# A change to a kernel

A Trainium2 kernel in raw Bass. Each change is traced through the code before it is run; then its result is given, and at the end why.

## The inputs

The reference program's inputs, by name, type and shape:

~~~text
x: float32 [2, 64, 256]
ctx_1024: float32 [2, 1024, 256]
L0_xattn_wq: float32 [1024, 256]
L0_xattn_wk: float32 [256, 256]
L0_xattn_wv: float32 [256, 256]
L0_xattn_wo: float32 [256, 1024]
L0_xattn_q_norm_w: float32 [64]
L0_xattn_k_norm_w: float32 [64]
L0_attn_input_norm_w: float32 [256]
L0_attn_a_log: float32 [256]
L0_attn_c_out: float32 [256]
L0_attn_d_skip: float32 [256]
L0_attn_ff_norm_w: float32 [256]
L0_attn_ff_fc_w: float32 [512, 256]
L0_attn_ff_proj_w: float32 [256, 512]
L0_ffn_router_w: float32 [256, 8]
L0_ffn_router_b: float32 [8]
L0_ffn_W1: float32 [8, 256, 128]
L0_ffn_b1: float32 [8, 128]
L0_ffn_W2: float32 [8, 128, 256]
L0_ffn_b2: float32 [8, 256]
L1_xattn_Wq: float32 [256, 256]
L1_xattn_bq: float32 [256]
L1_xattn_Wk: float32 [256, 256]
L1_xattn_bk: float32 [256]
L1_xattn_Wv: float32 [256, 256]
L1_xattn_bv: float32 [256]
L1_xattn_Wo: float32 [256, 256]
L1_xattn_bo: float32 [256]
L1_attn_Wq: float32 [256, 256]
L1_attn_bq: float32 [256]
L1_attn_Wk: float32 [256, 256]
L1_attn_bk: float32 [256]
L1_attn_Wv: float32 [256, 256]
L1_attn_bv: float32 [256]
L1_attn_Wo: float32 [256, 256]
L1_attn_bo: float32 [256]
L1_ffn_gate_w: float32 [256, 16]
L1_ffn_gate_b: float32 [16]
L1_ffn_shared_wg: float32 [256, 128]
L1_ffn_shared_wu: float32 [256, 128]
L1_ffn_shared_wd: float32 [128, 256]
L1_ffn_experts_wg: float32 [16, 256, 128]
L1_ffn_experts_wu: float32 [16, 256, 128]
L1_ffn_experts_wd: float32 [16, 128, 256]
~~~

## The kernel

This version passes the check below. Parts that the changes do not touch are left out, as marked.

~~~python
from contextlib import ExitStack
import numpy as np
import concourse.bass as bass
from concourse import mybir
ALU = mybir.AluOpType
ACT = mybir.ActivationFunctionType
AX = mybir.AxisListType
F32 = mybir.dt.float32
F32R = mybir.dt.float32r
U32 = mybir.dt.uint32
P = 128
B, T, D = 2, 64, 256
KT = D // P
S = 1024
NKEY = S // P
NCTX = B * NKEY
CHUNK = 512
H0, HK0, D0 = 16, 4, 64
G0 = H0 // HK0
H1, D1 = 16, 16
GRP1 = P // (2 * D1)
TILES = B * H0 // 2
FF = 512
E0, F0 = 8, 128
# ... lines 25 to 35 stand in the diff
    return order.index(name) + 1
def offsets(fields):
    at, out = 0, {}
    for name, n in fields:
# ... lines 40 to 45 left out
def build(nc, t):
    with ExitStack() as ctx:
        known = {}
        def sem(name):
            if name not in known:
                known[name] = nc.alloc_semaphore(name=name)
            return known[name]
# ... lines 53 to 60 left out
        def new(name, shape, dt=F32):
            return place(name, shape, dt, region(4 * int(np.prod(shape[1:]))))
        r_ctx = region(4 * 2 * KT * B * S + 4 * 4 * KT * 512)
        ctx_hi = place("ctx_hi", [P, KT, B * S], F32R, r_ctx)
        ctx_lo = place("ctx_lo", [P, KT, B * S], F32R, r_ctx + 4 * KT * B * S)
        r_w = r_ctx + 8 * KT * B * S
        wkv_hi = [place(f"wkv_hi{l}", [P, KT, 512], F32R, r_w + l * 8 * KT * 512) for l in range(2)]
        wkv_lo = [place(f"wkv_lo{l}", [P, KT, 512], F32R, r_w + (2 * l + 1) * 4 * KT * 512) for l in range(2)]
# ... lines 69 to 73 left out
        kstack = place("kstack", [P, 4, B * S], F32R, r_k)
        wdn = place("wdn", [P, E1 + 1, D], F32, r_k)
        vals = new("vals", [P, NCTX, D])
        r_pt = region(4 * 4 * NKEY * 256)
        pt = place("pt", [P, 4, NKEY, 256], F32, r_pt)
        ctx_raw = place("ctx_raw", [P, 4, KT, CHUNK], F32, r_pt)
        wkv_raw = [place(f"wkv_raw{l}", [P, KT, 512], F32, r_pt + 4 * 4 * KT * CHUNK + l * 4 * KT * 512)
# ... lines 81 to 87 left out
        wq0 = place("wq0", [P, KT, H0 * D0], F32, r_p)
        qstack = [new(f"qstack_{x}", [P, B, H0, T], F32R) for x in ("hi", "lo")]
        rw0 = new("rw0", [P, KT, E0])
        b2 = new("b2", [P, D])
        wq1 = new("wq1", [P, KT, D])
# ... lines 93 to 107 stand in the diff
        xs = new("xs", [P, D])
        zn = new("zn", [P, D])
        zT = new("zT", [P, KT, P])
        wide = new("wide", [P, 1024])
        q_sb = place("q_sb", [P, H0, D0], F32, r_p + 4 * KT * H0 * D0)
        qdup0 = [place("qdup0_hi", [P, H0, 2, D0], F32R, r_p),
# ... lines 114 to 121 left out
        scratch = new("scratch", [P, D])
# ... lines 123 to 132 left out
        att_v = att_v_t[:]
        sm = new("sm", [P, 400])
        half = new("half", [P, 16])
        hid = place("hid", [P, 2, 2, P], F32, r_p)
# ... lines 137 to 146 stand in the diff
        def col(name, i):
            at = COL_AT[name][0] + i
            return cols[:, at:at + 1]
        def const(name):
            at, n = CONST_AT[name]
            return consts[:, at:at + n]
        ident = const("ident")
        small = {}
        def s_(name, n=1):
            if name not in small:
                small[name] = (sum(k for _, k in small.values()), n)
                assert sum(k for _, k in small.values()) <= 400
            at, n = small[name]
            return sm[:, at:at + n]
        def then(eng, ins, name, n=1):
            ins.then_inc(sem(name), 1)
            eng.wait_ge(sem(name), n)
        block = ctx.enter_context(nc.Block())
        def loaded(eng, name):
            eng.wait_ge(sem("dma_" + name), 16)
        @block.sync
        def _(sp):
# ... lines 169 to 183 stand in the diff
            load("wq1", wq1[:], t["wq1"])
            load("wo1", wo1[:], t["wo1"])
            load("gw1", gw1[:], t["gw1"])
            sp.wait_ge(sem("pv0"), 4)
            load("fc", fc[:], t["fc"])
# ... lines 189 to 191 left out
            sp.wait_ge(sem("kv_mm1"), NCTX)
# ... lines 193 to 195 left out
            sp.wait_ge(sem("score1"), TILES)
# ... lines 197 to 201 left out
        def _(pool):
            then(pool, pool.memset(half[:], -0.5), "half_set")
            def rsqrt(name, n=1):
                pool.wait_ge(sem("var"), nth(ROOTS, name))
                pool.tensor_tensor(s_(name + "_rs", n), s_(name + "_ve", n), half[:, 0:n],
                                   ALU.pow).then_inc(sem("root"), 1)
            def key_rsqrt(i):
                pool.wait_ge(sem("kvar"), i + 1)
                if i >= 2:
# ... lines 211 to 243 stand in the diff
                pe.wait_ge(sem(f"ksplit{l}"), i + 1)
                if i >= 2:
                    pe.wait_ge(sem(f"kstack{l}"), i - 1)
# ... lines 247 to 255 stand in the diff
                for k in range(KT):
                    mm = pe.transpose(dst_ps[:, k * P:(k + 1) * P], src[:, k * P:(k + 1) * P], ident)
                mm.then_inc(sem("turned"), 1)
            def q_turn(l, part, n):
                slot = 4 * part + n if l == 0 else part
# ... lines 261 to 267 stand in the diff
                                      src.bitcast(F32).rearrange("p x d -> p (x d)"), ident)
# ... lines 269 to 276 stand in the diff
                    pe.wait_ge(sem(f"exp{l}"), i - 1)
                h = 2 * r
                grp = h // 4
                for part in range(2):
                    for c in range(S // 512):
                        mm = pe.matmul(wide_ps[i % 2][:, c * 512:(c + 1) * 512],
# ... lines 283 to 285 left out
                mm.then_inc(sem(f"score{l}"), 1)
            def p_turn(l, i):
                pe.wait_ge(sem(f"norm{l}"), i + 1)
                for hf in range(2):
                    if i >= 1:
                        pe.wait_ge(sem(f"pt_{('even', 'odd')[hf]}{l}"), i)
                    elif l == 0:
                        pe.wait_ge(sem("kstack0"), NCTX)
                    else:
                        pe.wait_ge(sem("kstack1"), NCTX)
                    for j in range(4):
                        kt = 4 * hf + j
                        mm = pe.transpose(tr_ps[hf][:, j * P:(j + 1) * P],
                                          prob[:, i % 3, kt * P:(kt + 1) * P], ident)
                    mm.then_inc(sem(f"p_turn{l}"), 1)
            def pv(l, g):
# ... lines 302 to 305 left out
                elif g == 0:
                    pe.wait_ge(sem(f"v{l}"), NCTX)
                    pe.wait_ge(sem(f"kn{l}"), NCTX)
                b, hf = divmod(g, 2)
                for kt in range(NKEY):
                    v = vals[:, b * NKEY + kt, :]
                    if l == 0:
                        for j in range(2):
                            mm = pe.matmul(pv_ps[g % 2][64 * j:64 * j + 64, 0:256],
# ... lines 315 to 317 left out
                    else:
                        for j in range(4):
                            f = P * hf + 32 * j
                            mm = pe.matmul(pv_ps[g % 2][32 * j:32 * j + 32, 0:P], v[:, f:f + 32],
                                           pt[:, (2 * g + j // 2) % 4, kt, (j % 2) * P:(j % 2 + 1) * P],
                                           start=(kt == 0), stop=(kt == NKEY - 1))
                mm.then_inc(sem(f"pv{l}"), 1)
# ... lines 325 to 332 left out
            def linear(out, lhs, rhs, n):
                for k in range(n):
                    mm = pe.matmul(out, lhs(k), rhs(k), start=(k == 0), stop=(k == n - 1))
# ... lines 336 to 338 left out
            for i in range(2):
                kv_mm(0, i)
            pe.wait_ge(sem("kept"), nth(KEPT, "lnA"))
            loaded(pe, "wq0")
            for n in range(2):
# ... lines 344 to 356 stand in the diff
                if i >= 1:
                    k_turn(1, i - 1)
            pe.wait_ge(sem("pv_read0"), 4)
            loaded(pe, "wo0")
            linear(bank_a[:, 0:D], lambda k: oT[:, k].rearrange("p b t -> p (b t)"),
# ... lines 362 to 369 left out
            pe.wait_ge(sem("kept"), nth(KEPT, "n2"))
            loaded(pe, "fc")
            for j in range(FF // P):
                mm = linear(bank_b[:, j * P:(j + 1) * P], lambda k: fc[:, k, j * P:(j + 1) * P],
                            lambda k: zT[:, k, :], KT)
            mm.then_inc(sem("ff_h"), 1)
# ... lines 376 to 383 left out
            pe.wait_ge(sem("kept"), nth(KEPT, "lnC"))
# ... lines 385 to 388 left out
            for e in range(E0):
                mm = linear((bank_c, bank_d)[e // 4][:, (e % 4) * P:(e % 4 + 1) * P],
                            lambda k: w1[:, k, e * F0:(e + 1) * F0], lambda k: zT[:, k, :], KT)
                if e % 4 == 3:
                    mm.then_inc(sem("moe_h"), 1)
# ... lines 394 to 396 left out
            pe.transpose(bank_a[0:E0, 0:P], s_("route0", E0), ident).then_inc(sem("route_turn"), 1)
# ... lines 398 to 415 left out
            pe.wait_ge(sem("kept"), nth(KEPT, "lnD"))
# ... lines 417 to 429 left out
            pe.wait_ge(sem("kept"), nth(KEPT, "lnE"))
# ... lines 431 to 435 left out
            mm.then_inc(sem("att_qk"), 1)
# ... lines 437 to 439 left out
            linear(bank_a[:, 0:P], lambda k: wide[:, k * P:(k + 1) * P],
                   lambda k: wide[:, (2 + k) * P:(3 + k) * P], KT).then_inc(sem("att_s"), 1)
            pe.wait_ge(sem("att_p"), 1)
            pe.transpose(bank_c[:, 0:P], att_p, ident).then_inc(sem("att_p_turn"), 1)
# ... lines 444 to 447 left out
            mm.then_inc(sem("att_o"), 1)
# ... lines 449 to 452 left out
            pe.wait_ge(sem("kept"), nth(KEPT, "lnF"))
# ... lines 454 to 456 left out
            for n in range(E1 + 3):
                if n <= E1:
# ... lines 459 to 461 left out
                    for gu in range(2):
                        mm = linear(banks[n % 2][:, gu * P:(gu + 1) * P],
                                    lambda k: wgu[:, n, k, gu * F1:(gu + 1) * F1],
                                    lambda k: zT[:, k, :], KT)
                    mm.then_inc(sem("exp_gu"), 1)
                if n >= 2:
# ... lines 468 to 473 left out
                    pe.matmul(banks[2 + m % 2][:, 0:D], hid[:, m % 2, 1, :], wdn[:, m, :],
                              start=True, stop=True).then_inc(sem("exp_dn"), 1)
        @block.scalar
        def _(act):
            def v_copy(i):
# ... lines 479 to 509 stand in the diff
                               tr_ps[0][:].rearrange("p (k q) -> p k q", k=4),
                               ACT.Copy).then_inc(sem(f"pt_even{l}"), 1)
            def attention(l):
                for i in range(TILES + 2):
                    if i < TILES:
# ... lines 515 to 541 stand in the diff
            for e in range(E0):
# ... lines 543 to 550 stand in the diff
                act.activation(att_parts[:, n, :], bank_a[:, 0:P], func,
                               scale=scale).then_inc(sem("att_parts"), 1)
            act.wait_ge(sem("att_nmax"), 1)
            act.activation(att_e, att_theta, ACT.Exp, bias=s_("att_nmax"),
                           accum_out=s_("att_sum")).then_inc(sem("att_exp"), 1)
            act.wait_ge(sem("g_logit"), 1)
            act.activation(s_("g_tanh", E1), s_("g_logit", E1), ACT.Tanh, scale=0.5).then_inc(sem("g_tanh"), 1)
            for n in range(E1 + 1):
# ... lines 559 to 561 left out
                act.activation(hid[:, n % 2, 0, :], banks[n % 2][:, 0:P], ACT.Tanh,
                               scale=0.5).then_inc(sem("exp_tanh"), 1)
        @block.vector
        def _(dve):
            count = [0]
            def link(ins):
                count[0] += 1
                ins.then_inc(sem("dve_link"), 1)
                dve.wait_ge(sem("dve_link"), count[0])
            def layer_norm(name, src):
                link(dve.bn_stats(s_("bn", 6), src))
                link(dve.bn_aggr(s_(name + "_mv", 2), s_("bn", 6)))
                dve.tensor_scalar(s_(name + "_ve"), s_(name + "_mv", 2)[:, 1:2], LN_EPS, None,
                                  ALU.add).then_inc(sem("var"), 1)
                dve.wait_ge(sem("root"), nth(ROOTS, name))
                ins = dve.tensor_scalar(zn[:], src, s_(name + "_mv", 2)[:, 0:1], s_(name + "_rs"),
# ... lines 578 to 582 left out
            def rms(name, src, out, weight):
                link(dve.tensor_tensor_reduce(scratch[:], src, src, 1.0, 0.0, ALU.mult, ALU.add,
                                              s_(name + "_ss")))
                dve.tensor_scalar(s_(name + "_ve"), s_(name + "_ss"), 1.0 / D, RMS_EPS, ALU.mult,
                                  ALU.add).then_inc(sem("var"), 1)
                dve.wait_ge(sem("root"), nth(ROOTS, name))
                return dve.scalar_tensor_tensor(out, src, s_(name + "_rs"), weight, ALU.mult, ALU.mult)
            def keep_turned(name, ps):
# ... lines 591 to 611 stand in the diff
                                            AX.X, ALU.add), "kss", i + 1)
                if i >= 2:
# ... lines 614 to 648 stand in the diff
                dve.tensor_scalar(prob[:, i % 3], prob[:, i % 3], rsum[:, l, i:i + 1], None,
# ... lines 650 to 655 stand in the diff
                                tr_ps[1][:].rearrange("p (k q) -> p k q", k=4)
                                ).then_inc(sem(f"pt_odd{l}"), 1)
            def pv_read(l, g):
                dve.wait_ge(sem(f"pv{l}"), g + 1)
                b, hf = divmod(g, 2)
# ... lines 661 to 664 left out
                else:
                    link(dve.tensor_scalar(scratch[:, 0:T], pv_ps[g % 2][:, 0:T],
                                           const("pairmask")[:, 0:1], None, ALU.mult))
                    dve.scalar_tensor_tensor(oT[:, hf, b, :], pv_ps[g % 2][:, T:2 * T],
                                             const("pairmask")[:, 1:2], scratch[:, 0:T], ALU.mult,
                                             ALU.add).then_inc(sem("pv_read1"), 1)
# ... lines 671 to 688 left out
            def route(name, values, n, factor):
# ... lines 690 to 697 left out
                link(dve.tensor_scalar(s_(name + "_a", n), const("iota")[:, 0:n], at[:, 0:1], w[:, 0:1],
                                       ALU.is_equal, ALU.mult))
                link(dve.tensor_scalar(s_(name + "_b", n), const("iota")[:, 0:n], at[:, 1:2], w[:, 1:2],
                                       ALU.is_equal, ALU.mult))
# ... lines 702 to 746 stand in the diff
            rms("rmB", zn[:], normed, row("inw")).then_inc(sem("turn_in"), 1)
            PAD = T // 2
            then(dve, dve.memset(scan[:].rearrange("p i k b t -> p (i k b) t")[:, :, 0:PAD], 0.0), "scan_zero")
            dve.wait_ge(sem("decay"), 2)
            pw = s_("pow", 12)
# ... lines 752 to 754 left out
            dve.wait_ge(sem("turned"), nth(TURNS, "normed"))
            for k in range(KT):
                src = bank_c[:, k * P:(k + 1) * P].rearrange("p (b t) -> p b t", b=B)
                dve.tensor_copy(scan[:, 0, k, :, PAD:], src).then_inc(sem("scan"), 1)
                dve.tensor_scalar(skip[:, k], src, col("dskip", k), None, ALU.mult).then_inc(sem("skip"), 1)
            for s in range(6):
                for k in range(KT):
                    dve.wait_ge(sem("scan"), 2 * s + k + 1)
                    now, at = scan[:, s % 2, k], PAD - 2 ** s
                    dve.scalar_tensor_tensor(scan[:, (s + 1) % 2, k, :, PAD:], now[:, :, at:at + T],
                                             pw[:, 2 * s + k:2 * s + k + 1], now[:, :, PAD:],
                                             ALU.mult, ALU.add).then_inc(sem("scan"), 1)
            dve.wait_ge(sem("skip"), 2)
            for k in range(KT):
                dve.wait_ge(sem("scan"), 2 * 6 + k + 1)
                ins = dve.scalar_tensor_tensor(
# ... lines 771 to 807 stand in the diff
            for n in range(E0 // 2):
                dve.wait_ge(sem("moe_out"), n + 1)
                for j in range(2):
                    e = 2 * n + j
                    last = e == E0 - 1
                    link(dve.scalar_tensor_tensor(
# ... lines 814 to 831 stand in the diff
                    ps = (bank_a, bank_b)[part][:, n * P:(n + 1) * P].rearrange("p (b t) -> p b t", b=B)
                    for b in range(B):
                        ins = dve.tensor_tensor(
                            qstack[part][:, b, 4 * n:4 * n + 4, :],
                            ps[:, b].unsqueeze(1).to_broadcast([P, 4, T]),
                            const("headmask").unsqueeze(2).to_broadcast([P, 4, T]), ALU.mult)
                ins.then_inc(sem("q_stacked1"), 1)
# ... lines 839 to 843 left out
            for j in range(2 * KT):
                dve.tensor_scalar(wide[:, j * P:(j + 1) * P], bank_b[:, j * P:(j + 1) * P],
                                  col(("abq", "abk")[j // KT], j % KT), None,
                                  ALU.add).then_inc(sem("att_qk_sb"), 1)
# ... lines 848 to 854 left out
            dve.tensor_scalar(s_("att_nmax"), s_("att_max"), -1.0, None, ALU.mult).then_inc(sem("att_nmax"), 1)
            dve.wait_ge(sem("att_exp"), 1)
            link(dve.reciprocal(s_("att_rsum"), s_("att_sum")))
            dve.tensor_scalar(att_p, att_e, s_("att_rsum"), None, ALU.mult).then_inc(sem("att_p"), 1)
            dve.wait_ge(sem("att_p_turn"), 1)
            dve.tensor_copy(att_pT, bank_c[:, 0:P]).then_inc(sem("att_pT"), 1)
            dve.wait_ge(sem("att_o"), 1)
            dve.tensor_copy(zT[:].rearrange("p k n -> p (k n)"), bank_b[:, 0:D]).then_inc(sem("att_oT"), 1)
# ... lines 863 to 867 left out
            dve.tensor_tensor(s_("g_logit", E1), bank_b[:, 0:E1], row("gb"), ALU.add).then_inc(sem("g_logit"), 1)
# ... lines 869 to 872 left out
            for n in range(E1 + 3):
                if n <= E1:
# ... lines 875 to 879 left out
                    dve.tensor_tensor(hid[:, n % 2, 1, :], hid[:, n % 2, 0, :], banks[n % 2][:, P:2 * P],
                                      ALU.mult).then_inc(sem("exp_h"), 1)
                if n >= 2:
                    m = n - 2
                    dve.wait_ge(sem("exp_dn"), m + 1)
                    w = 0.5 if m == 0 else r1[:, m - 1:m]
# ... lines 886 to 892 stand in the diff
    a = {k: np.asarray(v) for k, v in inputs.items()}
    def by_rows(w):
        return w.reshape(-1, P, w.shape[-1]).transpose(1, 0, 2)
    L0, L1, A = "L0_xattn_", "L1_xattn_", "L1_attn_"
    ctxT = a["ctx_1024"].reshape(B * S, D).T.reshape(KT, P, 4, CHUNK).transpose(2, 1, 0, 3)
    wo0 = a[L0 + "wo"].T.reshape(2, 2, G0, D0, D).transpose(0, 2, 1, 3, 4).reshape(H0 * D0, D)
    eye = np.eye(P, dtype=np.float32)
# ... lines 900 to 906 stand in the diff
    }
# ... lines 908 to 914 stand in the diff
    on_p = lambda v: v.reshape(-1, P).T
    cols = {"alog": on_p(a["L0_attn_a_log"]), "cout": on_p(a["L0_attn_c_out"]),
            "dskip": on_p(a["L0_attn_d_skip"]), "b1": a["L0_ffn_b1"].T, "abq": on_p(a[A + "bq"]),
            "abk": on_p(a[A + "bk"])}
    arrays = {
# ... lines 920 to 931 left out
        "wq1": by_rows(a[L1 + "Wq"].T),
        "wo1": by_rows(a[L1 + "Wo"].T),
        "watt": np.stack([by_rows(a[A + n].T) for n in ("Wq", "Wk", "Wv", "Wo")], axis=1),
# ... lines 935 to 940 stand in the diff
    }
    nc = _bacc.Bacc("TRN2", target_bir_lowering=False, num_devices=1)
    fed, t = {}, {}
    for name, v in arrays.items():
        fed["in_" + name] = np.ascontiguousarray(v)
# ... lines 946 to 950 left out
~~~

## The check

Each version is built for the chip and then run in the instruction-level simulator with its race detector on. The run must end, and the outputs must be finite and agree with the reference within bounds. A version can fail by a data race, a semaphore race, a deadlock, NaN or inf, wrong values, a read of memory that it has not written, or a refusal by the build. The simulator fills memory that was never written with NaN and refuses most reads of bytes that still belong to an earlier tile.

## Change 1, to the kernel above

~~~diff
--- before.py
+++ after.py
@@ -25,11 +25,11 @@
 E1, F1 = 16, 128
 LN_EPS, RMS_EPS = 1e-5, 1e-6
 FAR = -1e30
-ROWS = [("qn", D0), ("kn", D0), ("inw", D), ("ffw", D), ("rb", E0), ("kv1b", 2 * D), ("bq1", D),
+ROWS = [("inw", D), ("ffw", D), ("rb", E0), ("kv1b", 2 * D), ("bq1", D),
         ("bo1", D), ("abv", D), ("abo", D), ("gb", E1)]
 COLS = [("alog", KT), ("cout", KT), ("dskip", KT), ("b1", E0), ("abq", KT), ("abk", KT)]
 CONSTS = [("ident", P), ("headmask", GRP1), ("pairmask", 2), ("theta0", P), ("iota", E1)]
-ROOTS = ["lnA", "q0", "lnB", "rmB", "rmC", "lnC", "lnD", "lnE", "lnF"]
+ROOTS = ["lnA", "lnB", "rmB", "rmC", "lnC", "lnD", "lnE", "lnF"]
 KEPT = ["lnA", "n2", "lnC", "lnD", "lnE", "lnF"]
 TURNS = ["lnA", "normed", "scan_out", "n2", "lnC", "lnD", "lnE", "lnF"]
 def nth(order, name):
@@ -93,15 +93,15 @@
         wo1 = new("wo1", [P, KT, D])
         gw1 = new("gw1", [P, KT, E1])
         rows = new("rows", [P, NROW])
+        qk_w = new("qk_w", [P, 3, D0])
         cols = new("cols", [P, NCOL])
         consts = new("consts", [P, NCONST])
-        ksp = new("ksp", [P, 2, 4, 2, 64], F32R)
-        kn = new("kn", [P, 2, D])
+        ksp = new("ksp", [P, 3, 4, 2, 64], F32R)
+        kn = new("kn", [P, 3, D])
         ksq = new("ksq", [P, 2, D])
         kss = new("kss", [P, 2, 4])
         kvar = new("kvar", [P, 2, 4])
         krs = new("krs", [P, 2, 4])
-        mx = new("mx", [P, 2, TILES])
         nmx = new("nmx", [P, 2, TILES])
         sums = new("sums", [P, 2, TILES])
         rsum = new("rsum", [P, 2, TILES])
@@ -137,10 +137,14 @@
         assert top[0] <= nc.sbuf_usable_end, (top[0], nc.sbuf_usable_end)
         banks = [ctx.enter_context(nc.psum_tensor(f"bank{i}", [P, 512], F32)) for i in range(4)]
         wide_ps = [ctx.enter_context(nc.psum_tensor(f"wide{i}", [P, 1024], F32)) for i in range(2)]
-        kv_ps, tr_ps = banks[0:2], banks[2:4]
+        tr_ps = banks[2:4]
         pv_ps = banks[0:2]
         W0, W1_ = wide_ps[0], wide_ps[1]
         bank_a, bank_b, bank_c, bank_d = W0[:, 0:512], W0[:, 512:1024], W1_[:, 0:512], W1_[:, 512:1024]
+        def kv_bank(l, i):
+            return banks[i % 4] if l == 0 else banks[i % 2]
+        def turn_bank(l, i):
+            return (bank_a, bank_b)[i % 2] if l == 0 else banks[2 + i % 2][:]
         def row(name):
             at, n = ROW_AT[name]
             return rows[:, at:at + n]
@@ -169,15 +173,17 @@
             def load(name, dst, src):
                 sp.dma_start(dst, src).then_inc(sem("dma_" + name), 16)
             load("x", xs[:], t["x"])
-            load("consts", consts[:], t["consts"])
             load("wkv0", wkv_raw[0][:], t["wkv0"])
             load("ctx0", ctx_raw[:, 0], t["ctxT"][0])
+            load("consts", consts[:], t["consts"])
+            load("ctx1", ctx_raw[:, 1], t["ctxT"][1])
             load("wq0", wq0[:], t["wq0"])
-            load("rows", rows[:], t["rows"].partition_broadcast(P))
-            for c in range(1, 4):
-                load(f"ctx{c}", ctx_raw[:, c], t["ctxT"][c])
+            load("qk_w", qk_w[:, 0:2], t["qk_rows"].partition_broadcast(P))
+            load("ctx2", ctx_raw[:, 2], t["ctxT"][2])
+            load("ctx3", ctx_raw[:, 3], t["ctxT"][3])
             load("wkv1", wkv_raw[1][:], t["wkv1"])
             load("cols", cols[:], t["cols"])
+            load("rows", rows[:], t["rows"].partition_broadcast(P))
             load("wo0", wo0[:], t["wo0"])
             load("rw0", rw0[:], t["rw0"])
             load("b2", b2[0:E0, :], t["b2"])
@@ -211,33 +217,74 @@
                     pool.wait_ge(sem("kn0"), i - 1)
                 pool.tensor_tensor(krs[:, i % 2], kvar[:, i % 2], half[:, 0:4],
                                    ALU.pow).then_inc(sem("krs"), 1)
+            def ctx_lo_part(c):
+                c, hf = divmod(c, 2)
+                pool.wait_ge(sem("ctx_hi"), c + 1)
+                n = CHUNK // 2
+                sl = slice(c * CHUNK + hf * n, c * CHUNK + (hf + 1) * n)
+                pool.tensor_tensor(ctx_lo[:, :, sl], ctx_raw[:, c, :, hf * n:(hf + 1) * n],
+                                   ctx_hi[:, :, sl].bitcast(F32), ALU.subtract).then_inc(sem("ctx_lo_pool"), 1)
             rsqrt("lnA")
             key_rsqrt(0)
             key_rsqrt(1)
+            ctx_lo_part(4)
             key_rsqrt(2)
-            rsqrt("q0", 16)
-            for i in range(3, NCTX):
+            key_rsqrt(3)
+            ctx_lo_part(5)
+            key_rsqrt(4)
+            pool.wait_ge(sem("q_var"), 1)
+            for n in range(4):
+                pool.tensor_tensor(s_("q0_rs", 16)[:, 4 * n:4 * n + 4], s_("q0_ve", 16)[:, 4 * n:4 * n + 4],
+                                   half[:, 0:4], ALU.pow).then_inc(sem("q_root"), 1)
+                key_rsqrt(5 + n)
+            ctx_lo_part(6)
+            key_rsqrt(9)
+            ctx_lo_part(7)
+            for i in range(10, NCTX):
                 key_rsqrt(i)
-            for name in ("lnB", "rmB", "rmC", "lnC", "lnD", "lnE", "lnF"):
-                rsqrt(name)
+            pool.wait_ge(sem("wkv_split1"), 1)
+            pool.tensor_tensor(wkv_lo[1][:], wkv_raw[1][:], wkv_hi[1][:].bitcast(F32),
+                               ALU.subtract).then_inc(sem("wkv_split1"), 1)
+            def key_lo(i):
+                pool.wait_ge(sem("khi1"), i + 1)
+                pool.tensor_tensor(ksp[:, i % 3, :, 1, :], kn[:, i % 3].rearrange("p (h d) -> p h d", h=4),
+                                   ksp[:, i % 3, :, 0, :].bitcast(F32), ALU.subtract
+                                   ).then_inc(sem("ksplit1"), 1)
+            rsqrt("lnB")
+            rsqrt("rmB")
+            key_lo(0)
+            rsqrt("rmC")
+            for i in (1, 2, 3):
+                key_lo(i)
+            rsqrt("lnC")
+            for i in range(4, 12):
+                key_lo(i)
+            rsqrt("lnD")
+            for i in range(12, 16):
+                key_lo(i)
+            rsqrt("lnE")
+            rsqrt("lnF")
         @block.tensor
         def _(pe):
             def kv_mm(l, i):
                 c = i // 4
-                if i % 4 == 0 and l == 0:
-                    pe.wait_ge(sem("ctx_split"), 2 * (c + 1))
+                if i % 4 == 0 and l == 0 and c < 2:
+                    pe.wait_ge(sem("ctx_lo_dve"), c + 1)
+                if i % 2 == 0 and l == 0 and c >= 2:
+                    pe.wait_ge(sem("ctx_lo_pool"), i // 2 - 3)
                 if i == 0:
                     pe.wait_ge(sem(f"wkv_split{l}"), 2)
-                if i >= 2:
-                    pe.wait_ge(sem(f"kn{l}"), i - 1)
-                    pe.wait_ge(sem(f"v{l}"), i - 1)
+                ring = (4, 2)[l]
+                if i >= ring:
+                    pe.wait_ge(sem(f"kn{l}"), i - ring + 1)
+                    pe.wait_ge(sem(f"v{l}"), i - ring + 1)
                 elif l == 1:
                     pe.wait_ge(sem("pv_read0"), 4)
                 sl = slice(i * P, (i + 1) * P)
                 parts = [(ctx_hi, wkv_hi[l]), (ctx_lo, wkv_hi[l]), (ctx_hi, wkv_lo[l])]
                 for n, (a, w) in enumerate(parts):
                     for k in range(KT):
-                        mm = pe.matmul(kv_ps[i % 2][:], a[:, k, sl], w[:, k, :],
+                        mm = pe.matmul(kv_bank(l, i)[:], a[:, k, sl], w[:, k, :],
                                        start=(n == 0 and k == 0), stop=(n == 2 and k == KT - 1))
                 mm.then_inc(sem(f"kv_mm{l}"), 1)
             def k_turn(l, i):
@@ -247,9 +294,11 @@
                 elif l == 1:
                     pe.wait_ge(sem("pt_odd0"), TILES)
                     pe.wait_ge(sem("pt_even0"), TILES)
+                elif i == 0:
+                    pe.wait_ge(sem("kept"), nth(KEPT, "lnA"))
                 for h in range(4):
-                    mm = pe.transpose(tr_ps[i % 2][:, h * P:(h + 1) * P],
-                                      ksp[:, i % 2, h].bitcast(F32), ident)
+                    mm = pe.transpose(turn_bank(l, i)[:, h * P:(h + 1) * P],
+                                      ksp[:, i % 3, h].bitcast(F32), ident)
                 mm.then_inc(sem(f"k_turn{l}"), 1)
             def turn(name, src, dst_ps):
                 pe.wait_ge(sem("turn_in"), nth(TURNS, name))
@@ -261,7 +310,7 @@
                 pe.wait_ge(sem(f"q_split{l}"), part + 1)
                 if slot >= 2:
                     pe.wait_ge(sem(f"q_stacked{l}"), slot - 1)
-                dst = W0[:, (slot % 2) * 512:(slot % 2) * 512 + 512]
+                dst = (bank_c, bank_d)[slot % 2] if l == 0 else (bank_a, bank_b)[slot]
                 for j in range(4):
                     src = qdup0[part][:, 4 * n + j] if l == 0 else qdup1[part][:, j]
                     mm = pe.transpose(dst[:, j * P:(j + 1) * P],
@@ -269,8 +318,8 @@
                 mm.then_inc(sem(f"q_turn{l}"), 1)
             def score(l, i):
                 b, r = divmod(i, TILES // B)
-                if i % 8 == 0:
-                    pe.wait_ge(sem(f"kstack{l}"), NKEY * (b + 1))
+                if i == 0:
+                    pe.wait_ge(sem(f"kstack{l}"), NCTX)
                 if i == 0:
                     pe.wait_ge(sem(f"q_stacked{l}"), (8, 2)[l])
                 if i >= 2:
@@ -344,13 +393,14 @@
                 mm = linear(W1_[:, n * 512:(n + 1) * 512], lambda k: zT[:, k, :],
                             lambda k: wq0[:, k, n * 512:(n + 1) * 512], KT)
             mm.then_inc(sem("q0_mm"), 1)
-            for i in range(2, NCTX):
-                kv_mm(0, i)
-                k_turn(0, i - 2)
-                if i >= 8:
-                    q_turn(0, (i - 8) // 4, (i - 8) % 4)
-            k_turn(0, NCTX - 2)
-            k_turn(0, NCTX - 1)
+            for i in range(2, NCTX + 3):
+                if i < NCTX:
+                    kv_mm(0, i)
+                if i >= 3:
+                    k_turn(0, i - 3)
+                if i >= 12 and i < 16:
+                    q_turn(0, (i - 12) // 2, 2 * (i % 2))
+                    q_turn(0, (i - 12) // 2, 2 * (i % 2) + 1)
             attention(0)
             def step1(i):
                 kv_mm(1, i)
@@ -479,31 +529,39 @@
                 act.wait_ge(sem("kv_mm0"), i + 1)
                 if i >= 2:
                     act.wait_ge(sem("kss"), i - 1)
-                act.activation(ksq[:, i % 2], kv_ps[i % 2][:, 0:D], ACT.Square).then_inc(sem("ksq"), 1)
-                act.activation(vals[:, i], kv_ps[i % 2][:, D:2 * D], ACT.Copy).then_inc(sem("v0"), 1)
+                act.activation(ksq[:, i % 2], kv_bank(0, i)[:, 0:D], ACT.Square).then_inc(sem("ksq"), 1)
+                act.activation(vals[:, i], kv_bank(0, i)[:, D:2 * D], ACT.Copy).then_inc(sem("v0"), 1)
+            def k_hi(l, i):
+                act.wait_ge(sem(f"kn{l}"), i + 1)
+                if i >= 3:
+                    act.wait_ge(sem(f"k_turn{l}"), i - 2)
+                act.activation(ksp[:, i % 3, :, 0, :], kn[:, i % 3].rearrange("p (h d) -> p h d", h=4),
+                               ACT.Copy).then_inc(sem(f"khi{l}"), 1)
             def k_stack(l, i):
                 act.wait_ge(sem(f"k_turn{l}"), i + 1)
-                if l == 1 and i == 0:
-                    act.wait_ge(sem("score0"), TILES)
                 act.activation(kstack[:, :, i * P:(i + 1) * P],
-                               tr_ps[i % 2][:].rearrange("p (h k) -> p h k", h=4),
+                               turn_bank(l, i).rearrange("p (h k) -> p h k", h=4),
                                ACT.Copy).then_inc(sem(f"kstack{l}"), 1)
             def q_stack(slot):
                 part, n = divmod(slot, 4)
                 act.wait_ge(sem("q_turn0"), slot + 1)
-                for b in range(B):
-                    src = W0[:, (slot % 2) * 512:(slot % 2) * 512 + 512].rearrange(
-                        "p (h b t) -> p b h t", h=4, b=B)
-                    ins = act.activation(qstack[part][:, b, 4 * n:4 * n + 4, :], src[:, b], ACT.Copy)
-                ins.then_inc(sem("q_stacked0"), 1)
+                act.activation(qstack[part][:, :, 4 * n:4 * n + 4, :],
+                               (bank_c, bank_d)[slot % 2].rearrange("p (h b t) -> p b h t", h=4, b=B),
+                               ACT.Copy).then_inc(sem("q_stacked0"), 1)
+            def ctx_hi_part(c):
+                loaded(act, f"ctx{c}")
+                act.activation(ctx_hi[:, :, c * CHUNK:(c + 1) * CHUNK], ctx_raw[:, c],
+                               ACT.Copy).then_inc(sem("ctx_hi"), 1)
             def exp(l, i):
                 act.wait_ge(sem(f"nmx{l}"), i + 1)
                 if i >= 3:
                     act.wait_ge(sem(f"p_turn{l}"), 2 * (i - 2))
                 act.activation(prob[:, i % 3], wide_ps[i % 2][:], ACT.Exp, bias=nmx[:, l, i:i + 1],
-                               scale=SCALE[l], accum_out=sums[:, l, i:i + 1]).then_inc(sem(f"exp{l}"), 1)
+                               accum_out=sums[:, l, i:i + 1]).then_inc(sem(f"exp{l}"), 1)
             def pt_even(l, i):
                 act.wait_ge(sem(f"p_turn{l}"), 2 * i + 1)
+                if l == 0 and i == 4:
+                    act.wait_ge(sem("wkv_split1"), 2)
                 if i >= 8 and i % 4 == 0:
                     act.wait_ge(sem(f"pv{l}"), i // 4 - 1)
                 act.activation(pt[:, (i // 2) % 4, 0:4, (i % 2) * P:(i % 2 + 1) * P],
@@ -515,27 +573,47 @@
                         exp(l, i)
                     if i >= 2:
                         pt_even(l, i - 2)
+            loaded(act, "wkv0")
+            act.activation(wkv_hi[0][:], wkv_raw[0][:], ACT.Copy).then_inc(sem("wkv_split0"), 1)
+            ctx_hi_part(0)
+            ctx_hi_part(1)
+            for i in range(NCTX + 3):
+                if i < NCTX:
+                    v_copy(i)
+                if 1 <= i <= NCTX:
+                    k_hi(0, i - 1)
+                if i >= 3:
+                    k_stack(0, i - 3)
+                if i == 1:
+                    act.wait_ge(sem("q0_mm"), 1)
+                    act.activation(wide[:], W1_[:], ACT.Square).then_inc(sem("q_sq"), 1)
+                if i == 2:
+                    ctx_hi_part(2)
+                if i == 5:
+                    ctx_hi_part(3)
+                if i == 11:
+                    act.wait_ge(sem("q_ready"), 1)
+                    act.activation(qdup0[0][:], q_sb[:].unsqueeze(2).to_broadcast([P, H0, 2, D0]),
+                                   ACT.Copy).then_inc(sem("q_split0"), 1)
+                if 12 <= i < 16:
+                    q_stack(2 * (i - 12))
+                    q_stack(2 * (i - 12) + 1)
+            loaded(act, "wkv1")
+            act.activation(wkv_hi[1][:], wkv_raw[1][:], ACT.Copy).then_inc(sem("wkv_split1"), 1)
             loaded(act, "cols")
             then(act, act.activation(s_("ea", KT), cols[:, 0:KT], ACT.Exp), "decay")
             act.activation(s_("pow", 12)[:, 0:KT], s_("ea", KT), ACT.Exp, scale=-1.0).then_inc(sem("decay"), 1)
-            for i in range(2):
-                v_copy(i)
-            act.wait_ge(sem("q0_mm"), 1)
-            act.activation(wide[:], W1_[:], ACT.Square).then_inc(sem("q_sq"), 1)
-            for i in range(2, NCTX):
-                v_copy(i)
-                k_stack(0, i - 2)
-                if i >= 8:
-                    q_stack(i - 8)
-            k_stack(0, NCTX - 2)
-            k_stack(0, NCTX - 1)
             attention(0)
+            k_hi(1, 0)
+            k_hi(1, 1)
             k_stack(1, 0)
+            k_hi(1, 2)
             k_stack(1, 1)
             act.wait_ge(sem("ff_h"), 1)
             act.activation(wide[:, 0:FF], bank_b, ACT.Tanh, scale=0.5).then_inc(sem("ff_tanh"), 1)
-            for i in range(2, 6):
-                k_stack(1, i)
+            for i in range(3, 6):
+                k_hi(1, i)
+                k_stack(1, i - 1)
             act.wait_ge(sem("r_nmax"), 1)
             act.activation(s_("r_exp", E0), s_("r_logit", E0), ACT.Exp, bias=s_("r_nmax"),
                            accum_out=s_("r_sum")).then_inc(sem("r_exp"), 1)
@@ -543,8 +621,10 @@
                 act.wait_ge(sem("moe_h"), e // 4 + 1)
                 act.activation(wide[:, e * P:(e + 1) * P], (bank_c, bank_d)[e // 4][:, (e % 4) * P:(e % 4 + 1) * P],
                                ACT.Gelu, bias=col("b1", e)).then_inc(sem("moe_act"), 1)
-            for i in range(6, NCTX):
-                k_stack(1, i)
+            for i in range(6, NCTX + 1):
+                if i < NCTX:
+                    k_hi(1, i)
+                k_stack(1, i - 1)
             attention(1)
             act.wait_ge(sem("att_s"), 1)
             for n, (func, scale) in enumerate(((ACT.Tanh, 0.5), (ACT.Tanh, 1.0), (ACT.Relu, 1.0))):
@@ -591,21 +671,8 @@
                 dve.wait_ge(sem("turned"), nth(TURNS, name))
                 dve.tensor_copy(zT[:].rearrange("p k n -> p (k n)"), ps[:, 0:2 * P]
                                 ).then_inc(sem("kept"), 1)
-            def split(hi, lo, src, name):
-                then(dve, dve.tensor_copy(hi, src), name, split_at[name])
-                split_at[name] += 1
-                then(dve, dve.tensor_tensor(lo, src, hi.bitcast(F32), ALU.subtract), name, split_at[name])
-                split_at[name] += 1
-            split_at = {}
-            def split_ctx(c):
-                split_at.setdefault("ctx_split", 1)
-                loaded(dve, f"ctx{c}")
-                sl = slice(c * CHUNK, (c + 1) * CHUNK)
-                split(ctx_hi[:, :, sl], ctx_lo[:, :, sl], ctx_raw[:, c], "ctx_split")
-            def split_wkv(l):
-                split_at[f"wkv_split{l}"] = 1
-                loaded(dve, f"wkv{l}")
-                split(wkv_hi[l][:], wkv_lo[l][:], wkv_raw[l][:], f"wkv_split{l}")
+            def low(lo, src, hi, name):
+                dve.tensor_tensor(lo, src, hi.bitcast(F32), ALU.subtract).then_inc(sem(name), 1)
             def key_var(i):
                 dve.wait_ge(sem("ksq"), i + 1)
                 then(dve, dve.tensor_reduce(kss[:, i % 2], ksq[:, i % 2].rearrange("p (h d) -> p h d", h=4),
@@ -614,35 +681,33 @@
                     dve.wait_ge(sem("krs"), i - 1)
                 dve.tensor_scalar(kvar[:, i % 2], kss[:, i % 2], 1.0 / D0, RMS_EPS, ALU.mult,
                                   ALU.add).then_inc(sem("kvar"), 1)
-            def key_split(l, i):
-                if i >= 2:
-                    dve.wait_ge(sem(f"k_turn{l}"), i - 1)
-                if l == 0:
-                    dve.wait_ge(sem("krs"), i + 1)
-                    dve.wait_ge(sem("v0"), i + 1)
-                    then(dve, dve.tensor_tensor(
-                        kn[:, i % 2].rearrange("p (h d) -> p h d", h=4),
-                        kv_ps[i % 2][:, 0:D].rearrange("p (h d) -> p h d", h=4),
-                        krs[:, i % 2].unsqueeze(2).to_broadcast([P, 4, D0]), ALU.mult), "kn0", i + 1)
-                else:
-                    dve.wait_ge(sem("kv_mm1"), i + 1)
-                    if i == 0:
-                        loaded(dve, "rows")
-                    then(dve, dve.tensor_tensor(kn[:, i % 2], kv_ps[i % 2][:, 0:D], row("kv1b")[:, 0:D],
-                                                ALU.add), "kn1", i + 1)
-                    if i == 0:
-                        dve.wait_ge(sem("pv0"), 4)
-                    dve.tensor_tensor(vals[:, i], kv_ps[i % 2][:, D:2 * D], row("kv1b")[:, D:2 * D],
-                                      ALU.add).then_inc(sem("v1"), 1)
-                src = kn[:, i % 2].rearrange("p (h d) -> p h d", h=4)
-                link(dve.tensor_copy(ksp[:, i % 2, :, 0, :], src))
-                dve.tensor_tensor(ksp[:, i % 2, :, 1, :], src, ksp[:, i % 2, :, 0, :].bitcast(F32),
-                                  ALU.subtract).then_inc(sem(f"ksplit{l}"), 1)
+            def key_scale(i):
+                dve.wait_ge(sem("krs"), i + 1)
+                dve.wait_ge(sem("v0"), i + 1)
+                dve.tensor_tensor(kn[:, i % 3].rearrange("p (h d) -> p h d", h=4),
+                                  kv_bank(0, i)[:, 0:D].rearrange("p (h d) -> p h d", h=4),
+                                  krs[:, i % 2].unsqueeze(2).to_broadcast([P, 4, D0]),
+                                  ALU.mult).then_inc(sem("kn0"), 1)
+            def key_lo(i):
+                dve.wait_ge(sem("khi0"), i + 1)
+                low(ksp[:, i % 3, :, 1, :], kn[:, i % 3].rearrange("p (h d) -> p h d", h=4),
+                    ksp[:, i % 3, :, 0, :], "ksplit0")
+            def key_bias(i):
+                dve.wait_ge(sem("kv_mm1"), i + 1)
+                if i >= 3:
+                    dve.wait_ge(sem("ksplit1"), i - 2)
+                if i == 0:
+                    loaded(dve, "rows")
+                dve.tensor_tensor(kn[:, i % 3], kv_bank(1, i)[:, 0:D], row("kv1b")[:, 0:D],
+                                  ALU.add).then_inc(sem("kn1"), 1)
+                if i == 0:
+                    dve.wait_ge(sem("pv0"), 4)
+                dve.tensor_tensor(vals[:, i], kv_bank(1, i)[:, D:2 * D], row("kv1b")[:, D:2 * D],
+                                  ALU.add).then_inc(sem("v1"), 1)
             def row_max(l, i):
                 dve.wait_ge(sem(f"score{l}"), i + 1)
-                link(dve.tensor_reduce(mx[:, l, i:i + 1], wide_ps[i % 2][:], AX.X, ALU.max))
-                dve.tensor_scalar(nmx[:, l, i:i + 1], mx[:, l, i:i + 1], -SCALE[l], None,
-                                  ALU.mult).then_inc(sem(f"nmx{l}"), 1)
+                dve.tensor_reduce(nmx[:, l, i:i + 1], wide_ps[i % 2][:], AX.X, ALU.max,
+                                  negate=True).then_inc(sem(f"nmx{l}"), 1)
             def norm(l, i):
                 dve.wait_ge(sem(f"exp{l}"), i + 1)
                 link(dve.reciprocal(rsum[:, l, i:i + 1], sums[:, l, i:i + 1]))
@@ -650,6 +715,8 @@
                                   ALU.mult).then_inc(sem(f"norm{l}"), 1)
             def pt_odd(l, i):
                 dve.wait_ge(sem(f"p_turn{l}"), 2 * i + 2)
+                if l == 0 and i == 4:
+                    dve.wait_ge(sem("wkv_split1"), 2)
                 if i >= 8 and i % 4 == 0:
                     dve.wait_ge(sem(f"pv{l}"), i // 4 - 1)
                 dve.tensor_copy(pt[:, (i // 2) % 4, 4:8, (i % 2) * P:(i % 2 + 1) * P],
@@ -702,45 +769,40 @@
                 then(dve, dve.tensor_tensor(s_(name, n), s_(name + "_a", n), s_(name + "_b", n), ALU.add), name)
             loaded(dve, "x")
             layer_norm("lnA", xs[:])
-            split_wkv(0)
-            split_ctx(0)
-            keep_turned("lnA", bank_a)
-            key_var(0)
-            key_var(1)
-            key_split(0, 0)
-            loaded(dve, "rows")
-            link(dve.tensor_tensor(scratch[:, 0:D0], row("qn"), row("kn"), ALU.mult))
-            split_ctx(1)
-            key_var(2)
-            key_split(0, 1)
-            dve.wait_ge(sem("q_sq"), 1)
-            link(dve.tensor_reduce(s_("q0_ss", 16), wide[:].rearrange("p (h d) -> p h d", h=H0), AX.X, ALU.add))
-            dve.tensor_scalar(s_("q0_ve", 16), s_("q0_ss", 16), 1.0 / D0, RMS_EPS, ALU.mult,
-                              ALU.add).then_inc(sem("var"), 1)
-            key_var(3)
-            key_split(0, 2)
-            split_ctx(2)
-            dve.wait_ge(sem("root"), nth(ROOTS, "q0"))
-            link(dve.tensor_tensor(q_sb[:], W1_[:].rearrange("p (h d) -> p h d", h=H0),
-                                   s_("q0_rs", 16).unsqueeze(2).to_broadcast([P, H0, D0]), ALU.mult))
-            key_var(4)
-            key_split(0, 3)
-            link(dve.tensor_tensor(q_sb[:], q_sb[:],
-                                   scratch[:, 0:D0].unsqueeze(1).to_broadcast([P, H0, D0]), ALU.mult))
-            key_var(5)
-            key_split(0, 4)
-            twice = q_sb[:].unsqueeze(2).to_broadcast([P, H0, 2, D0])
-            then(dve, dve.tensor_copy(qdup0[0][:], twice), "q_split0", 1)
-            split_ctx(3)
-            key_var(6)
-            key_split(0, 5)
-            then(dve, dve.tensor_tensor(qdup0[1][:], twice, qdup0[0][:].bitcast(F32), ALU.subtract),
-                 "q_split0", 2)
-            for i in range(7, NCTX):
-                key_var(i)
-                key_split(0, i - 1)
-            key_split(0, NCTX - 1)
-            split_wkv(1)
+            dve.wait_ge(sem("wkv_split0"), 1)
+            low(wkv_lo[0][:], wkv_raw[0][:], wkv_hi[0][:], "wkv_split0")
+            for c in range(2):
+                dve.wait_ge(sem("ctx_hi"), c + 1)
+                sl = slice(c * CHUNK, (c + 1) * CHUNK)
+                low(ctx_lo[:, :, sl], ctx_raw[:, c], ctx_hi[:, :, sl], "ctx_lo_dve")
+                if c == 0:
+                    keep_turned("lnA", bank_a)
+            for i in range(NCTX + 2):
+                if i < NCTX:
+                    key_var(i)
+                if 1 <= i <= NCTX:
+                    key_scale(i - 1)
+                if i >= 2:
+                    key_lo(i - 2)
+                if i == 3:
+                    dve.wait_ge(sem("q_sq"), 1)
+                    link(dve.tensor_reduce(s_("q0_ss", 16), wide[:].rearrange("p (h d) -> p h d", h=H0),
+                                           AX.X, ALU.add))
+                    dve.tensor_scalar(s_("q0_ve", 16), s_("q0_ss", 16), 1.0 / D0, RMS_EPS, ALU.mult,
+                                      ALU.add).then_inc(sem("q_var"), 1)
+                if i == 5:
+                    loaded(dve, "qk_w")
+                    link(dve.tensor_tensor(qk_w[:, 2], qk_w[:, 0], qk_w[:, 1], ALU.mult))
+                if i == 9:
+                    dve.wait_ge(sem("q_root"), 4)
+                    link(dve.tensor_tensor(q_sb[:], W1_[:].rearrange("p (h d) -> p h d", h=H0),
+                                           s_("q0_rs", 16).unsqueeze(2).to_broadcast([P, H0, D0]), ALU.mult))
+                if i == 10:
+                    dve.tensor_tensor(q_sb[:], q_sb[:], qk_w[:, 2].unsqueeze(1).to_broadcast([P, H0, D0]),
+                                      ALU.mult).then_inc(sem("q_ready"), 1)
+                if i == 12:
+                    dve.wait_ge(sem("q_split0"), 1)
+                    low(qdup0[1][:], q_sb[:].unsqueeze(2).to_broadcast([P, H0, 2, D0]), qdup0[0][:], "q_split0")
             attention(0)
             residual(bank_a[:, 0:D], "out0_mm")
             layer_norm("lnB", xs[:])
@@ -771,37 +833,37 @@
                     scan_out[:, k * P:(k + 1) * P].rearrange("p (b t) -> p b t", b=B), scan[:, 0, k, :, PAD:],
                     col("cout", k), skip[:, k], ALU.mult, ALU.add)
             ins.then_inc(sem("turn_in"), 1)
-            key_split(1, 0)
+            key_bias(0)
             dve.wait_ge(sem("turned"), nth(TURNS, "scan_out"))
             link(dve.tensor_tensor(x1[:], zn[:], bank_a[:, 0:D], ALU.add))
             rms("rmC", x1[:], normed, row("ffw")).then_inc(sem("turn_in"), 1)
-            key_split(1, 1)
+            key_bias(1)
             keep_turned("n2", bank_c)
-            key_split(1, 2)
+            key_bias(2)
             dve.wait_ge(sem("ff_tanh"), 1)
             dve.scalar_tensor_tensor(wide[:, 0:FF], wide[:, 0:FF], 1.0, bank_b, ALU.add,
                                      ALU.mult).then_inc(sem("ff_act"), 1)
             link(dve.tensor_tensor(acc[:], xs[:], x1[:], ALU.add))
-            key_split(1, 3)
+            key_bias(3)
             dve.wait_ge(sem("ff_out"), 1)
             link(dve.scalar_tensor_tensor(xs[:], bank_d[:, 0:D], 0.5, acc[:], ALU.mult, ALU.add))
             layer_norm("lnC", xs[:])
-            key_split(1, 4)
+            key_bias(4)
             keep_turned("lnC", bank_a)
-            key_split(1, 5)
+            key_bias(5)
             dve.wait_ge(sem("router_mm"), 1)
             link(dve.tensor_tensor(s_("r_logit", E0), bank_b[:, 0:E0], row("rb"), ALU.add))
             link(dve.max(s_("r_top", 8), s_("r_logit", E0)))
             dve.tensor_scalar(s_("r_nmax"), s_("r_top", 8)[:, 0:1], -1.0, None, ALU.mult).then_inc(sem("r_nmax"), 1)
-            key_split(1, 6)
+            key_bias(6)
             dve.wait_ge(sem("r_exp"), 1)
             link(dve.reciprocal(s_("r_rsum"), s_("r_sum")))
             link(dve.tensor_scalar(s_("r_p", E0), s_("r_exp", E0), s_("r_rsum"), None, ALU.mult))
             route("route0", s_("r_p", E0), E0, 1.0)
-            key_split(1, 7)
+            key_bias(7)
             dve.wait_ge(sem("route_turn"), 1)
             dve.tensor_copy(routeT[0:E0, :], bank_a[0:E0, 0:P]).then_inc(sem("routeT"), 1)
-            key_split(1, 8)
+            key_bias(8)
             dve.wait_ge(sem("moe_b2"), 1)
             then(dve, dve.tensor_tensor(acc[:], xs[:], bank_b[:, 0:D], ALU.add), "moe_acc")
             r0 = s_("route0", E0)
@@ -814,18 +876,18 @@
                         (xs if last else acc)[:], (bank_a, bank_b, bank_c, bank_d)[n][:, j * D:(j + 1) * D],
                         r0[:, e:e + 1], acc[:], ALU.mult, ALU.add))
                 if n < 3:
-                    key_split(1, 9 + n)
+                    key_bias(9 + n)
             layer_norm("lnD", xs[:])
-            key_split(1, 12)
+            key_bias(12)
             keep_turned("lnD", bank_a)
-            key_split(1, 13)
+            key_bias(13)
             dve.wait_ge(sem("q1_mm"), 1)
             link(dve.tensor_tensor(acc[:], bank_b[:, 0:D], row("bq1"), ALU.add))
             twice = acc[:].rearrange("p (g d) -> p g d", g=4).unsqueeze(2).to_broadcast([P, 4, 2, 64])
             then(dve, dve.tensor_copy(qdup1[0][:], twice), "q_split1", 1)
             dve.tensor_tensor(qdup1[1][:], twice, qdup1[0][:].bitcast(F32), ALU.subtract).then_inc(sem("q_split1"), 1)
-            key_split(1, 14)
-            key_split(1, 15)
+            key_bias(14)
+            key_bias(15)
             for part in range(2):
                 dve.wait_ge(sem("q_turn1"), part + 1)
                 for n in range(4):
@@ -886,7 +948,6 @@
                     then(dve, dve.scalar_tensor_tensor(acc[:], banks[2 + m % 2][:, 0:D], w, acc[:],
                                                        ALU.mult, ALU.add), "exp_sum", m + 1)
             dve.tensor_copy(xs[:], acc[:]).then_inc(sem("x_final"), 1)
-SCALE = (1.0, 0.25)
 def kernel(**inputs):
     import concourse.bacc as _bacc
     from concourse.bass_utils import run_bass_kernel_spmd as _run
@@ -900,7 +961,7 @@
     p = np.arange(P)
     consts = {
         "ident": eye,
-        "headmask": ((p % 64) // D1)[:, None] == np.arange(GRP1)[None, :],
+        "headmask": (((p % 64) // D1)[:, None] == np.arange(GRP1)[None, :]) / 4.0,
         "pairmask": ((p % 32) // D1)[:, None] == np.arange(2)[None, :],
         "theta0": np.where((p // T)[:, None] == (p // T)[None, :], 0.6, FAR),
         "iota": np.tile(np.arange(E1), (P, 1)),
@@ -908,7 +969,7 @@
     f = "L1_ffn_"
     gu = np.concatenate([np.concatenate([a[f + "shared_wg"][None], a[f + "experts_wg"]]),
                          np.concatenate([a[f + "shared_wu"][None], a[f + "experts_wu"]])], axis=2)
-    rows = {"qn": a[L0 + "q_norm_w"], "kn": a[L0 + "k_norm_w"], "inw": a["L0_attn_input_norm_w"],
+    rows = {"inw": a["L0_attn_input_norm_w"],
             "ffw": a["L0_attn_ff_norm_w"], "rb": a["L0_ffn_router_b"],
             "kv1b": np.concatenate([a[L1 + "bk"], a[L1 + "bv"]]), "bq1": a[L1 + "bq"],
             "bo1": a[L1 + "bo"], "abv": a[A + "bv"], "abo": a[A + "bo"], "gb": a[f + "gate_b"]}
@@ -935,6 +996,7 @@
         "gw1": by_rows(a[f + "gate_w"]),
         "wgu": gu.reshape(E1 + 1, KT, P, 2 * F1).transpose(2, 0, 1, 3),
         "wdn": np.concatenate([a[f + "shared_wd"][None], a[f + "experts_wd"]]).transpose(1, 0, 2),
+        "qk_rows": np.concatenate([a[L0 + "q_norm_w"], a[L0 + "k_norm_w"]]),
         "rows": np.concatenate([rows[n] for n, _ in ROWS]),
         "cols": np.concatenate([cols[n] for n, _ in COLS], axis=1),
         "consts": np.concatenate([consts[n].astype(np.float32) for n, _ in CONSTS], axis=1),
~~~

### Trace

Step 1, hunks in order.
- ROWS loses `qn`, `kn`; ROOTS loses `q0`. `qk_w` [P,3,64] is new; `ksp` and `kn` go to three slots; `mx` goes.
- `kv_bank`: layer 0 uses banks 0 to 3. `turn_bank`: layer 0 uses bank_a and bank_b.
- sync: loads reordered, `rows` moved after `cols`, `qk_w` added.
- pool: `ctx_lo_part`, `q_root`, `wkv_lo[1]`, `key_lo` for layer 1.
- PE: waits on `ctx_lo_dve`/`ctx_lo_pool`, ring 4, new `kept` wait, q turns in bank_c/bank_d, `score` waits for all of kstack.
- ACT: hi halves (`ctx_hi`, `k_hi`, wkv, qdup0), scale gone from `exp`, waits before `pt_even` 4, `score0` wait removed.
- DVE: `low`, `key_scale`, `key_lo`, `key_bias`, `negate=True`, new prologue; `split_*` and the early `loaded(dve, "rows")` are gone.
- Host: headmask / 4, `qk_rows`.

Step 2. Are the context halves counted correctly? Pool parts 4, 5, 6, 7 cover columns 1024 to 2047, 256 each. PE waits `i // 2 - 3`: 1 at i=8, 2 at 10, 3 at 12, 4 at 14. Tiles 8 and 9 match part 4, tiles 14 and 15 part 7. Tiles 0 to 7 use `ctx_lo_dve` 1 and 2. The counts agree.

Step 3. Can the layer 0 prologue lock up? Pool's part 4 waits `ctx_hi` 3, which ACT raises at i=2 after `k_hi(0, 1)`. That needs `kn0` 2, thus `krs` 2, already raised by `key_rsqrt(1)`. Pool then waits `q_var`, raised at DVE i=3, which needs `krs` 3 from `key_rsqrt(2)`, earlier in Pool's order. At DVE i=9, `q_root` 4 precedes `key_rsqrt(8)`. ACT i=11 needs `q_ready` from DVE i=10. At PE i=14, `q_turn` part 1 needs `q_split0` 2, raised at DVE i=12. ACT at i=12 needs `q_turn0` 2, raised at PE i=12. It runs through.

Step 4. Ring of kv banks: `kv_mm(0, 4)` rewrites banks[0] and waits `kn0` 1 and `v0` 1, the two readers of tile 0. At i=15 it waits 12 and 12. `key_scale` waits `v0`, so ACT and DVE do not meet in a bank. `p_turn` then takes banks 2 and 3 after `norm0`, which DVE issues after every `key_scale`, and after `kstack0` 16. Closed.

Step 5. bank_a holds the lnA turn until DVE copies it; `k_turn(0, 0)` waits `kept` lnA. bank_c/bank_d hold q0 until DVE's product at i=9; `q_turn` waits `q_split0`, behind `q_ready`, behind that read. Scores overwrite W0 after `kstack0` 16, and W1 after `q_stacked0` 8. Nothing open here.

Step 6. Three slots of `ksp` and `kn`. Layer 0: `k_hi(0, 3)` rewrites slot 0 after `k_turn0` 1. `key_scale(3)`, DVE trip 4, follows `key_lo(0)`, trip 2, which waited `khi0` 1. Layer 1: `key_bias(3)` waits `ksplit1` 1, so Pool has read slot 0 and ACT before it. `k_hi(1, 0)` rewrites slot 0 last read by `k_turn(0, 15)`; ACT passed `k_turn0` 16 in `k_stack(0, 15)`. All ordered by waits.

Step 7. pt slots are 8192 bytes. `wkv_raw[1]` lies at 20480 to 24575, in slot 2, kt 4 to 7, first written at tile 4. Both pt writers wait `wkv_split1` 2 there, after Pool's read. The removed `score0` wait: ACT's `exp(0, 15)` waited `nmx0` 16, behind `score0` 16, before `k_stack(1, 0)`. So kstack is free.

Step 8. Values. Layer 1 had scale 0.25 on both exp and maximum; headmask / 4 scales q exactly by a power of two, and layer 0 had 1.0. `negate=True` with max should give the negative maximum, which `bias` needs; the Trainium skill does not say more.

Step 9. Pool in layer 1: `key_lo(0)` sits before rmC and needs `kn1` 1 from `key_bias(0)`, before `rms("rmC")`. `key_lo(3)` before lnC needs `key_bias(3)`, before lnC. `key_lo(11)` before lnD needs `key_bias(11)`, at n=2. ACT raises `khi1` 7 only after the eight Gelus, so a `k_turn(1, 6)` on PE before `moe_h` would block; the places of `step1` are left out, so this stays unproved.

Step 10. `load("qk_w", qk_w[:, 0:2], ...)` gives a [128,2,64] destination and a [128,128] source, equal in bytes. Whether the builder minds is not shown. Space grows by 2048 + 1024 + 768 - 512 - 128 = 3200 bytes per partition; the total cannot be formed.

Step 11. Who waits for `rows`? Before, DVE ran `loaded(dve, "rows")` ahead of the `qn` by `kn` product, covering every later read. That wait is deleted with the product, since `qk_w` has its own. The remaining one is in `key_bias`: `if i == 0: loaded(dve, "rows")`. DVE order after the prologue is `attention(0)`, `residual(...)`, `layer_norm("lnB", xs[:])`, then `rms("rmB", zn[:], normed, row("inw"))`, then the scan, and only then `key_bias(0)`. So `row("inw")`, columns 0 to 255 of `rows`, is read before any printed DVE wait on `dma_rows`.

Step 12. Does another wait cover it? PE waits `loaded(pe, "wo0")`, and wo0 is issued after rows on the same queue; `out0_mm` carries that to DVE. The Trainium skill's DMA page says that completion is not FIFO per issuing engine, and that only the full 16 shows that all data landed. `wo0` therefore may prove nothing about `rows`. ACT's `loaded(act, "cols")` concerns another transfer. The bodies of `residual` and `attention` on DVE are left out; no printed line there waits for rows.

Step 13. Weighing. The rings, banks and counts close. The forecast is a data race between the DMA write of `rows` and the DVE read of `row("inw")` in rmB, present on every schedule because no printed edge joins them, even where the load lands much earlier. Less likely are a PE/ACT cycle around `moe_h` through unseen `step1` places, and a refusal over shape or space.

Verdict before the run: it fails with a data race (chance of passing: 36 in 100).

### Result

The version passed the check.

## Why change 1 passed

A near version deadlocked:

~~~text
DeadlockException: Deadlock detected!
simulate(): machine quiescent with 45 timeline(s) still parked — deadlock:
  core 0 I-142: parked on SemWait { wait: SyncWait { sync_type: semaphore, id: 123, ant_name: Some("kv_mm1"), wait_mode: sem_ge_imm, wait_value: Some(16), wait_reg: None }, receive_overhead_ns: 0 }
  core 0 I-2036: parked on SemWait { wait: SyncWait { sync_type: semaphore, id: 166, ant_name: Some("kn1"), wait_mode: sem_ge_imm, wait_value: Some(1), wait_reg: None }, receive_overhead_ns: 8 }
[cut]
~~~

From that version to this one:

~~~diff
--- before.py
+++ after.py
@@ -30,5 +30,5 @@
 COLS = [("alog", KT), ("cout", KT), ("dskip", KT), ("b1", E0), ("abq", KT), ("abk", KT)]
 CONSTS = [("ident", P), ("headmask", GRP1), ("pairmask", 2), ("theta0", P), ("iota", E1)]
-ROOTS = ["lnA", "q0", "lnB", "rmB", "rmC", "lnC", "lnD", "lnE", "lnF"]
+ROOTS = ["lnA", "lnB", "rmB", "rmC", "lnC", "lnD", "lnE", "lnF"]
 KEPT = ["lnA", "n2", "lnC", "lnD", "lnE", "lnF"]
 TURNS = ["lnA", "normed", "scan_out", "n2", "lnC", "lnD", "lnE", "lnF"]
@@ -233,5 +233,5 @@
             ctx_lo_part(5)
             key_rsqrt(4)
-            pool.wait_ge(sem("var"), nth(ROOTS, "q0"))
+            pool.wait_ge(sem("q_var"), 1)
             for n in range(4):
                 pool.tensor_tensor(s_("q0_rs", 16)[:, 4 * n:4 * n + 4], s_("q0_ve", 16)[:, 4 * n:4 * n + 4],
@@ -790,5 +790,5 @@
                                            AX.X, ALU.add))
                     dve.tensor_scalar(s_("q0_ve", 16), s_("q0_ss", 16), 1.0 / D0, RMS_EPS, ALU.mult,
-                                      ALU.add).then_inc(sem("var"), 1)
+                                      ALU.add).then_inc(sem("q_var"), 1)
                 if i == 5:
                     loaded(dve, "qk_w")
~~~

The easiest place to break was the ordinal bookkeeping. `rsqrt` waits `nth(ROOTS, name)` on `var` and raises `root`; DVE then waits `root` for the same ordinal. The change takes the q0 roots out of `rsqrt` and gives them `q_root`, so q0 no longer raises `root`. `ROOTS = ["lnA", "lnB", "rmB", ...]` drops the name too, and `q_var` keeps q0 out of `var`. lnA is then 1 and lnB 2 on both semaphores, and Pool's eight `rsqrt` calls follow the list's eight names.

The near version kept `q0` in ROOTS and on `var`. Its `var` count was right: lnA 1, q0 2, lnB 3. Its `root` count was not: Pool raised 1 for lnA and 2 for lnB, while DVE in `layer_norm("lnB", xs[:])` waited for 3. Pool then waited for `var` 4 for rmB, which DVE never reached. `key_bias(0)`, which first raises `kn1`, comes after rmB in DVE order. This fits I-2036, parked on `kn1` at 1, and likely I-142 is the sync wait on `kv_mm1` for 16. The visible lines name neither engine nor the `root` wait.

The rule comes from the code: a wait's ordinal must not exceed the increments that can reach it. That edit to ROOTS without the two `q_var` lines would not get as far as a count: Pool's `nth(ROOTS, "q0")` would look up a name that the list no longer holds, and `order.index` would raise while the kernel is built; not run.

On a chip. No chip run of this version is shown, and a pass in the simulator leaves that open.

The trace in hindsight. Steps 11 to 13 turned "before any printed DVE wait on `dma_rows`" into "present on every schedule". Step 12 itself noted that `residual` and `attention` are not printed, so the printed lines never established that race. The pass shows only that the checker saw none; the edge that covers `row("inw")` is the one that step 12 names, PE's wait for `wo0` carried to DVE by `out0_mm`.

No step recounted `root`. Step 1 wrote only "ROOTS loses `q0`", and step 3 counted `q_root` and `q_var` without asking what lnB now waits for. Setting `dve.wait_ge(sem("root"), nth(ROOTS, name))` against Pool's printed calls gives 1 to 8 on both sides.

Step 7 holds: `wkv_raw[1]` lies in kt 4 to 7, and both writers wait. It could have added that only `pt_odd` writes those kt; `pt_even` writes kt 0 to 3.

To carry over. When one producer in a list-indexed semaphore chain moves to its own semaphore, recount every later ordinal on both the request and the reply semaphore against the list.
